# A change to a kernel

A Trainium2 kernel in raw Bass. Each change is traced through the code before it is run; then its result is given, and at the end why.

## The inputs

From the reference program:

~~~python
kernel_name = 'mk_seq_postln_d1_jaxref_r8_d602ba'
_drawn_inputs = setup_inputs
def setup_inputs(seed: int=0):
    np.random.seed(seed)
    _w = jnp.asarray
    def _L0_attn_setup():
        import jax, jax.numpy as jnp
        import numpy as np
        DIM = 128
        N_HEADS = 16
        B, T = (2, 256)
        key = jax.random.key(seed)
        ks = jax.random.split(key, 9)
        s = 1.0 / np.sqrt(DIM)
        return {'x': jax.random.normal(ks[0], (B, T, DIM), dtype=jnp.float32), 'Wq': jax.random.normal(ks[1], (DIM, DIM), dtype=jnp.float32) * s, 'bq': jnp.zeros((DIM,), dtype=jnp.float32), 'Wk': jax.random.normal(ks[2], (DIM, DIM), dtype=jnp.float32) * s, 'bk': jnp.zeros((DIM,), dtype=jnp.float32), 'Wv': jax.random.normal(ks[3], (DIM, DIM), dtype=jnp.float32) * s, 'bv': jnp.zeros((DIM,), dtype=jnp.float32), 'Wo': jax.random.normal(ks[4], (DIM, DIM), dtype=jnp.float32) * s, 'bo': jnp.zeros((DIM,), dtype=jnp.float32)}
    _L0_attn_in = _L0_attn_setup()
    def _L0_ffn_setup():
        import jax, jax.numpy as jnp
        import numpy as np
        B, S, D, E, F = (2, 128, 128, 14, 256)
        key = jax.random.key(seed)
        k0, k1, k2, k3 = jax.random.split(key, 4)
        h = jax.random.normal(k0, (B, S, D), jnp.float32)
        gate_w = jax.random.normal(k1, (E, D), jnp.float32) * 0.02
        w1 = jax.random.normal(k2, (E, D, F), jnp.float32) * (1.0 / np.sqrt(D).astype(np.float32))
        b1 = jnp.zeros((E, F), jnp.float32)
        w2 = jax.random.normal(k3, (E, F, D), jnp.float32) * (1.0 / np.sqrt(F).astype(np.float32))
        b2 = jnp.zeros((E, D), jnp.float32)
        return {'h': h, 'gate_w': gate_w, 'w1': w1, 'b1': b1, 'w2': w2, 'b2': b2}
    _L0_ffn_in = _L0_ffn_setup()
    _d = {'L0_attn_x': _L0_attn_in['x'], 'L0_attn_Wq': _L0_attn_in['Wq'], 'L0_attn_bq': _L0_attn_in['bq'], 'L0_attn_Wk': _L0_attn_in['Wk'], 'L0_attn_bk': _L0_attn_in['bk'], 'L0_attn_Wv': _L0_attn_in['Wv'], 'L0_attn_bv': _L0_attn_in['bv'], 'L0_attn_Wo': _L0_attn_in['Wo'], 'L0_attn_bo': _L0_attn_in['bo'], 'L0_ffn_gate_w': _L0_ffn_in['gate_w'], 'L0_ffn_w1': _L0_ffn_in['w1'], 'L0_ffn_b1': _L0_ffn_in['b1'], 'L0_ffn_w2': _L0_ffn_in['w2'], 'L0_ffn_b2': _L0_ffn_in['b2']}
    _x0 = _d['L0_attn_x']
    _d['L0_attn_x'] = jax.random.normal(jax.random.fold_in(jax.random.key(seed), 1), (8, 512, 128), dtype=_x0.dtype)
    del _x0
    return _d
def setup_inputs(seed=0):
    import zlib
    import numpy as np
    out = dict(_drawn_inputs(seed))
    spreads = {'L0_attn_bq': (0.0, 0.63),
     'L0_attn_bk': (0.0, 0.8),
     'L0_attn_bv': (0.0, 0.1),
     'L0_attn_bo': (0.0, 0.1),
     'L0_ffn_b1': (0.0, 0.348),
     'L0_ffn_b2': (0.0, 0.1)}
    factors = {}
    for name, (base, spread) in spreads.items():
        noise = np.random.default_rng([zlib.crc32(name.encode()), seed]).standard_normal(out[name].shape)
        drawn = base * np.exp(spread * noise) if base else spread * noise
        out[name] = jnp.asarray(drawn.astype(out[name].dtype))
    for name, factor in factors.items():
        out[name] = (out[name] * factor).astype(out[name].dtype)
    return out
~~~

## The kernel

This version passes the check below. Parts that the changes do not touch are left out, as marked.

~~~python
from contextlib import ExitStack
import concourse.bass as bass
from concourse import mybir
ALU = mybir.AluOpType
ACT = mybir.ActivationFunctionType
AX = mybir.AxisListType
F32 = mybir.dt.float32
F32R = mybir.dt.float32r
BF16 = mybir.dt.bfloat16
I32 = mybir.dt.int32
def post_ln_attention_moe(nc, x, xT, WqT, bq, WkT, bk, WvT, bv, WoT, bo, gateT, w1, b1T, w2, b2, out):
    B, T, D = x.shape
    P = 128
    H = 16
    HD = D // H
    NQ = T // P
    NG = H // 4
    E, _, F = w1.shape
    FC = F // P
    NTOK = B * T
    TILES = NTOK // P
    TOPK = 2
    REG = NTOK + P
    ROW = D + 4
    DUMP = E * REG
    STEP = 16
    LAG = 2
    LOOK = 4
    WR = 4
    B1_AT, W2_AT, B2_AT, WCOLS = F, F + FC, 2 * F + FC, 2 * F + FC + D
    FIN = 4
    NT = NTOK * TOPK // P + E - 1
    KNOWN = B - 2
    FULL = 32
    assert FULL <= (KNOWN * T * TOPK - E * (P - 1)) // P
    SCALE = 1.0 / float(D) ** 0.5
    EPS = 1e-5
    NEG = -1e30
    NBANK = 10
    NUNIT = 5
    EB = NQ * E
    with ExitStack() as ctx:
        def sb(name, shape, dt=F32):
            return ctx.enter_context(nc.sbuf_tensor(name, shape, dt))
        def sem(name):
            return ctx.enter_context(nc.semaphore(name))
        dq = nc.dram_tensor("dq", [H, HD, 8, T], BF16).ap()
        dk = nc.dram_tensor("dk", [2, H, HD, 8, T], BF16).ap()
        xs_dram = nc.dram_tensor("xs_dram", [DUMP + P, ROW], F32).ap()
        o_dram = nc.dram_tensor("o_dram", [TOPK * NTOK, D], F32).ap()
        ident = sb("ident", [P, P])
# ... lines 52 to 57 left out
        DG = D + E
# ... lines 59 to 73 left out
        kst = sb("kst", [P, NG, 2, 2, T], BF16)
# ... lines 75 to 79 left out
        TB = T // 32
# ... lines 81 to 93 left out
        x1s = [[sb(f"x1_{parity}_{choice}", [P, NQ, ROW]) for choice in ("first", "second")]
               for parity in ("even", "odd")]
# ... lines 96 to 118 left out
        rest = sb("rest", [P, 1])
        tabs_i = sb("tabs_i", [P, E], I32)
        first_free = sb("first_free", [1, E], I32)
        tile_no = sb("tile_no", [P, 1])
        tile_tab = sb("tile_tab", [P, 2])
        tile_ei = [sb(n, [2, P], I32) for n in ("tiles_first", "tiles_rest")]
        pad = sb("pad", [P, ROW])
        gw = sb("gw", [P, 6, TILES])
        xs = sb("xs", [P, STEP, ROW])
        xsT = sb("xsT", [P, 2, P])
        w_cur = sb("w_cur", [P, WR, WCOLS])
        hT_sb = sb("hT_sb", [P, 2, F])
        PICK = 8
        PICKS = ((0, 1, 2), (0, 2), (0, 4), (0,))
        PICK_OF = {("q", 1): (0, 0), ("q", 2): (1, 3), ("q", 3): (3, 4), ("k", 1): (0, 2), ("k", 2): (2, 1), ("k", 3): (3, 0)}
        picks = probs[:].rearrange("p u h t -> p (u h t)").bitcast(BF16)[:, 0:len(PICKS) * (PICK + 2 * P)].rearrange(
            "p (n x) -> p n x", n=len(PICKS))
        k_ones = sb("k_ones", [P, 1])
        y_sb = probs[:, 0, 0, 0:STEP * D].rearrange("p (n d) -> p n d", d=D)
        diag = probs[:].rearrange("p u h t -> p (u h t)")[:, STEP * D:(STEP + B * TOPK * NQ) * D].rearrange(
            "p (q k i w) -> p q k i w", q=B, k=TOPK, i=NQ)
# ... lines 140 to 146 left out
        psum = ctx.enter_context(nc.psum_tensor("psum", [P, 8, T], F32))
# ... lines 148 to 151 left out
        S = {n: sem(n) for n in """
# ... lines 153 to 167 left out
        ITEMS = ("m", "ot", "q", "k", "va", "vb", "on", "woa", "wob", "rk")
        filled = {n: sem(n + "_filled") for n in ITEMS if n not in ("ot", "on")}
        drained = {n: sem(n + "_drained") for n in ITEMS if n not in ("q", "k")}
# ... lines 171 to 177 left out
        MISC = {
# ... lines 179 to 181 left out
        PART_STEP = 2
        UNIT_AT = {1: 0, 3: 1, 5: 2, 7: 3, 9: 4}
        UNIT_PARTS = ([(0, 3, 0)], [(1, 3, 0)], [(0, 2, 0), (0, 0, 3 * P)], [(1, 2, 0), (1, 0, 3 * P)],
                      [(0, 1, 0), (1, 1, 2 * P)])
        M_AT = 3
        PV_AT = {6: (0,), 7: (1,), 9: (3, 2)}
        PV_MASKS = {0: 4, 1: 4, 3: 5, 2: 6}
        OT_AT = 0
        FOLD_AT = {0: 0, 3: 1, 6: 2}
        SHARED_AT = {(1, 4): "woa", (1, 6): "wob", (3, 9): "rk"}
        STATS_AT = {(1, 5): (0, 1), (1, 7): (2, 3)}
        AGGR_AT = (1, 8)
        LOGITS_AT = (2, 2)
        LN_AT = {(2, 6): (0, 1), (2, 8): (2, 3)}
        TOP_AT = {(2, 4): (0,), (2, 6): (1,), (2, 8): (2,), (3, 1): (3,), (3, 2): (4,), (3, 4): (5,), (3, 6): (6,)}
        RANK_AT = {(0, 1): (0,), (0, 3): (1,), (0, 5): (2,)}
        NTOP = 13
        LAST = {
# ... lines 200 to 207 left out
        TABLE_AT = ((2, 6), (3, 2), (3, 6), (3, 7))
        BIAS_AT = (0, 3)
        SCATTER_AT = {(0, 1): (0, 1), (1, 0): (2,), (1, 1): (3,), (2, 0): (4, 5), (2, 1): (6, 7)}
        def live(b):
            return 0 <= b < B
        def closing(b):
            return b == B - 1
        def misc_of(b):
            return LAST["misc"] if closing(b) else MISC
        def ahead(b, c, n):
            return b + (c + n) // NG, (c + n) % NG
        def owner(b, c, item):
            if item == "m":
                bb, cc = ahead(b, c, 1)
                return bb, cc, bb * NG + cc
            bb = b + {"q": 1, "k": 2, "va": 0, "vb": 0}.get(item, -1)
            return bb, None, bb
        ORDER = sorted(MISC)
        def before(b, c, k):
            n = ORDER.index((3, 9) if misc_of(b)[c, k] == "rk" else (c, k))
            bb = b
            for _ in range(3 * len(ORDER)):
                n -= 1
                if n < 0:
                    n, bb = len(ORDER) - 1, bb - 1
                item = MISC[ORDER[n]]
                ob, _, count = owner(bb, ORDER[n][0], item)
                if live(ob):
                    return item, count + 1
            return None
        def batches(body):
            for b in range(-1, B + 1):
                body(b, b % 2)
        def lookup(engine, row, top, j):
            at = j if j < FULL else j - FULL
            _, found = nc.values_load_multi_w_load_instructions(
                tile_ei[j >= FULL][row:row + 1, at:at + LOOK], engines=(engine,), min_val=0, max_val=top,
                skip_runtime_bounds_check_because="the table's entries are clamped as they are made")
            return found
        def y_bank(j):
            return psum[:, 4 + (j % 2 if j < FULL else j % 4), 0:D]
        TAIL = {
            "pe": {(0, 5): (0, 1), (0, 7): (2,), (0, 9): (3,), (1, 0): (4, 5), (1, 4): (6,),
                   (1, 6): (7, 8, 9, 10, 11)},
            "act": {(0, 5): (0, 1, 2, 3), (1, 0): (4, 5), (1, 4): (6, 7, 8), (2, 4): (9, 10), (3, 2): (11,)},
            "dve": {(0, 9): (4,), (1, 1): (5, 6), (1, 5): (7,), (1, 9): (8,), (2, 5): (9,), (2, 9): (10,),
                    (3, 3): (11,), (3, 7): (12,)}}
        DVE_AHEAD = 4
        SPREADS = ((0, 1), (2, 3), (4, 5), (6,), (7,))
        POOL_ADDS = {0: 0, 2: 0, 4: 1}
        TAIL_STEPS = {"pe": 12, "act": 12, "dve": 13}
        TABLE_STEP = 13
        TAKE_STEP = 16
        OUT_AHEAD = 4
        OUT_FIRST = 9
        FIRST_STEPS = 16
        TAB_STEPS = 13
        DIAG_FROM = 14
        def tile_live(j, count=NT):
            return 0 <= j < count
        def seg(g, j):
            h = g % 2
            at = {0: h * T, 1: 2 * T + h * T, 3: 2 * T + h * T + 3 * P, 2: 4 * T + h * 2 * P}[j]
            return at, T - P * j
        def pad_rows(eng, engine, first, end):
            eng.wait_ge(S["free_known"], 1)
            _, rows = nc.values_load_multi_w_load_instructions(
                first_free[0:1, first:end], engines=(engine,), min_val=0, max_val=DUMP,
                skip_runtime_bounds_check_because="a region holds every token and a tile more")
            for row in rows:
                eng.dma_start(xs_dram[bass.ds(row, P), :], pad[:]).then_inc(S["padded"], 16)
        block = ctx.enter_context(nc.Block())
        @block.sync
        def _(sp):
# ... lines 282 to 288 left out
            def load_weights():
                sp.dma_start(xTv_sb[:], xT[0]).then_inc(S["xTv_loaded"], 16)
                sp.dma_start(wv_sb[:, 0:D], WvT).then_inc(S["weights_loaded"], 16)
            def load_wo():
                for g in range(4):
                    for dst, src in ((wo_sb[32 * g:32 * g + 32, 0:D], WoT), (bv_sb[32 * g:32 * g + 32, :], bv)):
                        sp.dma_start(dst, src.rearrange("(c g d) n -> g c (d n)", c=NG, g=4)[g]
                                     ).then_inc(S["wo_loaded"], 16)
                sp.dma_start(bo_bc[:], bo.to_broadcast([P, D])).then_inc(S["wo_loaded"], 16)
            def load_biases():
                sp.dma_start(b1_sb[:], b1T).then_inc(S["experts_loaded"], 16)
                sp.dma_start(experts[:, :, B2_AT:WCOLS],
                             b2.to_broadcast([P, E * D]).rearrange("p (e d) -> p e d", e=E)
                             ).then_inc(S["experts_loaded"], 16)
            def load_experts(part):
                if part == 0:
                    sp.dma_start(experts[:, :, 0:F], w1.rearrange("e d f -> d e f")).then_inc(S["experts_loaded"], 16)
                else:
                    ch = part - 1
                    sp.dma_start(experts[:, :, W2_AT + P * ch:W2_AT + P * ch + D],
                                 w2.rearrange("e (c p) d -> c p e d", c=FC)[ch]).then_inc(S["experts_loaded"], 16)
            def load_stacks(b, c, odd):
                if b == 0 and c == 0:
                    return
                if not (b == 0):
                    sp.wait_ge(S["st_filled"], (b - 1) * NBANK * NG + (c + 1) * NBANK)
                sp.wait_ge(S["k_stored"], (b + 1) * 48)
                for h in range(2):
# ... lines 317 to 322 left out
            def store_part(b, name, n, odd):
                d = (dq if name == "q" else dk[odd]).rearrange("h d r t -> (h d) r t")
                if name == "q":
                    rows = {1: d[:, 0:3], 2: d[:, 3:6:2], 3: d[:, 4:5]}[n]
                else:
                    rows = {1: d[:, 2:5], 2: d[:, 1:6:4], 3: d[:, 0:1]}[n]
                sp.wait_ge(S[name + "_parts"], 3 * b + n)
                first = 4 * HD if b == 0 else 0
                sp.dma_start(rows[first:P], part[f"{name}_{n}"][first:P, :].unsqueeze(1).to_broadcast(
                    [P - first, rows.shape[1], T])).then_inc(S[name + "_stored"], 16)
            def store_parts(b, name, odd):
                if name == "q" or not (b == 1):
                    for cc in range(NG):
                        taken = b if name == "q" else b - 1
                        if cc == 0:
                            taken = taken - 1
                        if not (taken == 0):
                            sp.wait_ge(qk_loaded[cc], taken * 48)
                for n in (1, 2, 3):
                    store_part(b, name, n, odd)
            def load_tiles(first, end):
                for j in range(first, end):
                    if (j - first) % LOOK == 0:
                        found = lookup(mybir.EngineType.SP, 1, DUMP, j)
                    if j >= STEP:
                        sp.wait_ge(y_scattered[j % STEP], 16 * (j // STEP))
                    sp.dma_start(xs[:, j % STEP, :], xs_dram[bass.ds(found[(j - first) % LOOK], P), :]
                                 ).then_inc(xs_loaded[j % STEP], 16)
# ... lines 351 to 408 left out
            def load_results(q, rows, loaded):
                per = TOPK * len(rows)
                sp.dma_start(fin_o[:, q, rows[0]:rows[-1] + 1, :, :].rearrange("p i k d -> p (i k) d"),
                             o_dram[q * T * TOPK:(q + 1) * T * TOPK, :].rearrange("(p r) d -> p r d", p=P)
                             [:, TOPK * rows[0]:TOPK * rows[0] + per, :]).then_inc(loaded, 16)
            def store_results(q, rows):
                sp.dma_start(out[q].rearrange("(i p) d -> p i d", p=P)[:, rows[0]:rows[-1] + 1, :],
                             xr[:, q * T:(q + 1) * T].rearrange("p (i d) -> p i d", i=NQ)[:, rows[0]:rows[-1] + 1, :]
                             ).then_inc(out_stored, 16)
# ... lines 418 to 479 left out
            def reciprocal_spread(b):
                pool.wait_ge(S["aggr_ready"], NQ * (b + 1))
                pool.tensor_scalar(vpe[:], mv[:, :, 1], EPS, None, ALU.add).then_inc(S["vpe_ready"], 1)
                pool.tensor_scalar(moff[:], mv[:, :, 0], -1.0, None, ALU.mult).then_inc(S["moff_link"], 1)
                pool.wait_ge(S["vpe_ready"], b + 1)
                pool.tensor_tensor(rstd[:], vpe[:], mhalf[:], ALU.pow).then_inc(S["rstd_ready"], 1)
                pool.wait_ge(S["rstd_ready"], b + 1)
                pool.wait_ge(S["moff_link"], b + 1)
                pool.tensor_tensor(moff[:], moff[:], rstd[:], ALU.mult).then_inc(S["moff_ready"], 1)
# ... lines 489 to 521 left out
            def add_bias(b):
                pool.wait_ge(S["x_loaded"], 16 * (b + 1))
                if not (b == 0):
                    pool.wait_ge(drained["wob"], b)
                else:
                    pool.wait_ge(S["bo_folded"], 2)
                pool.tensor_tensor(xbo[:], xb[:], bo_bc[:].unsqueeze(1).to_broadcast([P, NQ, D]),
                                   ALU.add).then_inc(S["xbo_ready"], 1)
            def place_ids(b, odd):
                if not (b < 2):
                    pool.wait_ge(scattered[odd], (b - odd) * (NQ * TOPK * 8))
                if not (b == 0):
                    pool.wait_ge(S["slot_ready"], b)
                for k in range(TOPK):
                    pool.tensor_copy(x1s[odd][k][:, :, D:D + 1].bitcast(I32), slot[:, k, :].unsqueeze(2)
                                     ).then_inc(S["x1_ids"], 1)
                pool.wait_ge(S["x1_ids"], TOPK * (b + 1))
                pool.tensor_scalar(slot[:], slot[:], float(T * TOPK), None, ALU.add).then_inc(S["slot_ready"], 1)
            def send_rows(b, c, p, odd):
                at = LAST["scatter"] if closing(b) else SCATTER_AT
                if (c, p) in at and live(b - 2):
                    send(b - 2, odd, at[c, p])
            def send(b, odd, these):
                if 0 in these:
                    pool.wait_ge(S["pos_ready"], b + 1)
                    pool.wait_ge(S["x1_ids"], TOPK * (b + 1))
                    pool.wait_ge(S["x1b_ready"], b + 1)
                for n in these:
                    k, i = n // NQ, n % NQ
                    pool.indirect_dma_start(
                        xs_dram, bass.IndirectOffsetOnAxis(pos[:, odd, k, i:i + 1], 0), x1s[odd][k][:, i, :], None,
                        bounds_check=DUMP - 1).then_inc(scattered[odd], 16)
            def put_out(first, end):
                for j in range(first, end):
                    u = j % STEP
                    pool.wait_ge(S["y_copied"], j + 1)
                    pool.indirect_dma_start(
                        o_dram, bass.IndirectOffsetOnAxis(xs[:, u, D:D + 1].bitcast(I32), 0), y_sb[:, u, :], None,
                        bounds_check=TOPK * NTOK - 1, oob_is_err=False).then_inc(y_scattered[u], 16)
# ... lines 561 to 563 left out
            def add_rows(q):
                pool.wait_ge(S["clipped"], q + 1)
                rows = xr[:, q * T:(q + 1) * T]
                pool.tensor_tensor(rows, rows, fin[:, q % FIN, :], ALU.add).then_inc(S["residual_pool"], 1)
# ... lines 568 to 587 left out
        def _(act):
            def exp_bank(b, c, k):
                n = (b * NG + c) * NBANK + k
                act.wait_ge(S["st_filled"], n + 1)
                if k == 0 and not (b * NG + c < 2):
                    act.wait_ge(S["pv_filled"], b * NG + c - 1)
                p, kk = k // 5, k % 5
                act.activation(probs[:, c % 2, p, kk * T:(kk + 1) * T], ps_t[:, k % 2, :], ACT.Exp,
                               scale=SCALE).then_inc(S["exp_done"], 1)
            def take_part(b, name, n, bank):
                if n == 1:
                    act.wait_ge(filled[name], b + 1)
                    if b == 0:
                        act.wait_ge(S["const_loaded"], 64)
                    else:
                        act.wait_ge(S[name + "_stored"], b * 48)
                else:
                    act.wait_ge(S[name + "_left"], 2 * b + n - 1)
                act.activation(part[f"{name}_{n}"][:], bank, ACT.Identity,
                               bias=(bq_sb if name == "q" else bk_sb)[:, 0:1]).then_inc(S[name + "_parts"], 1)
            def keep_values(b, item, odd):
                first = 0 if item == "va" else 2
                halves = ps_m[:, 0:2 * DG].rearrange("p (i w) -> p i w", i=2)
                act.wait_ge(filled[item], b + 1)
                if b == 0:
                    act.wait_ge(S["const_ready"], 4)
                act.activation(vst[:, first:first + 2, :, 0:HD],
                               halves[:, :, 0:D].rearrange("p i (h d) -> p i h d", d=HD), ACT.Copy)
                act.activation(x_lg[:, odd, first:first + 2, :], halves[:, :, D:DG], ACT.Copy
                               ).then_inc(drained[item], 1)
            def layernorm_rows(b, rows, odd):
                if not (b < 2):
                    act.wait_ge(scattered[odd], (b - odd) * (NQ * TOPK * 8))
                    act.wait_ge(S["xr_copied"], 16 * (b - 1))
                act.wait_ge(S["moff_ready"], b + 1)
                for i in rows:
                    act.activation(x1s[odd][0][:, i, 0:D], y[:, i, :], ACT.Identity, bias=moff[:, i:i + 1],
                                   scale=rstd[:, i:i + 1]).then_inc(S["x1_ready"], 1)
            def body(b, odd):
                for c in range(NG):
                    for k in range(NBANK):
                        if k == M_AT + 1 and live(owner(b, c, "m")[0]):
                            _, oc, n = owner(b, c, "m")
                            act.wait_ge(filled["m"], n + 1)
                            if not (n < 2):
                                act.wait_ge(S["m_rows"], 32 * (n - 1))
                            act.activation(nmpart[:, oc % 2, :], ps_o[0:32, 0:P], ACT.Copy).then_inc(drained["m"], 1)
                        if k == M_AT + (1 if b == -1 else 3) and live(owner(b, c, "m")[0]):
                            _, oc, n = owner(b, c, "m")
                            act.wait_ge(drained["m"], n + 1)
                            for row in range(2):
                                act.dma_start(qst[6 + row:P:64, oc, :, :].rearrange("h e (i q) -> h e i q", i=NQ),
# ... lines 640 to 668 left out
            act.wait_ge(S["picks_ready"], 2 + sum(len(rows) for rows in PICKS) + 4)
            for e in range(2):
                act.wait_ge(S["picked"], 1 + e)
                act.activation(kst[0:64, 0, 0, e, :], psum[0:64, 5 + e, :], ACT.Identity, bias=k_ones[0:64, 0:1]
                               ).then_inc(S["stacked_act"], 1)
            act.wait_ge(S["picked"], 4)
            act.activation(qst[:, 0, 1, :], ps_t[:, 0, :], ACT.Copy).then_inc(S["stacked_act"], 1)
            def step(j):
                if tile_live(j):
                    u = j % STEP
                    act.wait_ge(S["xsT_filled"], j + 1)
                    if j >= 2:
                        act.wait_ge(S["h_filled"], j - 1)
                    act.activation(xsT[:, u % 2, :], psum[:, u % 2, 0:P], ACT.Copy).then_inc(S["xsT_copied"], 1)
                j -= 1
                if tile_live(j):
                    u = j % STEP
                    act.wait_ge(S["h_filled"], j + 1)
                    if j >= 2:
                        act.wait_ge(S["y_filled"], j - 1)
                    for ch in range(FC):
                        last = act.activation(hT_sb[:, u % 2, P * ch:P * ch + P], psum[:, 2 + u % 2, P * ch:P * ch + P],
                                              ACT.Gelu, bias=w_cur[:, u % WR, B1_AT + ch:B1_AT + ch + 1])
                    last.then_inc(S["gelu_done"], 1)
            batches(body)
            act.wait_ge(S["top_link"], NTOP * B)
            act.activation(lgm[:], lgm[:], ACT.Exp).then_inc(S["gate_exp"], 1)
            act.activation(dm[:], dm[:], ACT.Exp).then_inc(S["gate_exp"], 1)
            def diagonal(n):
                q, k, i = n // (TOPK * NQ), n // NQ % TOPK, n % NQ
                act.activation(diag[:, q, k, i, :], ident[:], ACT.Copy,
                               scale=gw[:, 4 + k, q * NQ + i:q * NQ + i + 1]).then_inc(S["diag_ready"], 1)
            for j in range(TAIL_STEPS["act"], NT + 1):
                step(j)
                if j == DIAG_FROM:
                    act.wait_ge(S["gate_link"], 8)
                if DIAG_FROM <= j < DIAG_FROM + B * TOPK * NQ:
                    diagonal(j - DIAG_FROM)
            for q in range(B):
                act.wait_ge(S["fin_off"], 1 + [q in these for these in SPREADS].index(True))
                for n in range(NQ):
                    rows = xr[:, q * T + P * n:q * T + P * n + P]
                    last = act.activation(rows, rows, ACT.Identity, bias=fin_off[:, q % 4, n:n + 1],
                                          scale=fin_rs[:, q % 4, n:n + 1])
                    if n % 2:
                        last.then_inc(S["fin_ready"], 1)
        @block.tensor
        def _(pe):
            def score_unit(b, c, u):
# ... lines 718 to 728 left out
                for h in range(2):
# ... lines 730 to 740 left out
                    pe.matmul(diag_blocks, bident[:], bmask[:, 0:diag_blocks.shape[1], :],
                              start=False, stop=True, skip_group_check=True).then_inc(S["s_filled"], 1)
            def score_bank(b, c, k):
                n = (b * NG + c) * NBANK + k
# ... lines 745 to 749 left out
                for g in (2 * pair, 2 * pair + 1):
                    for j in range(NQ):
                        at, w = seg(g, j)
                        if at // T == kk:
                            last = pe.matmul(ps_t[:, k % 2, at % T:at % T + w],
                                             kst[:, c, g % 2, pair, P * j:P * j + P],
                                             qst[:, c, pair, P * j:T], start=True, stop=True)
                last.then_inc(S["st_filled"], 1)
            def pv(b, c, tiles):
                n = b * NG + c
                pe.wait_ge(S["masked"], 6 * n + max(PV_MASKS[j] for j in tiles))
                if 0 in tiles:
                    pe.wait_ge(drained["vb"], b + 1)
                    if live(ahead(b, c, 2)[0]):
                        pe.wait_ge(drained["m"], n + 3)
                    else:
                        pe.wait_ge(drained["ot"], n)
                for j in tiles:
                    for g in range(4):
# ... lines 769 to 772 left out
                if 2 in tiles:
                    last.then_inc(S["pv_filled"], 1)
            def turn_maxima(b, c):
                n = b * NG + c
                pe.wait_ge(S["m_split"], n + 1)
                if not (n < 3):
                    pe.wait_ge(drained["ot"], n - 2)
                pe.matmul(ps_o[:, 0:P], nmq[:, c % 2, :], bident[:], start=True,
                          stop=True, skip_group_check=True).then_inc(filled["m"], 1)
            def project(b, name, bank):
                if b == 0:
                    pe.wait_ge(S["const_loaded"], 64)
                pe.wait_ge(S["xT_loaded"], 16 * (b + 1))
                pe.matmul(bank, (wq_sb if name == "q" else wk_sb)[:], xT_sb[:], start=True, stop=True,
                          skip_group_check=True).then_inc(filled[name], 1)
            def take_off(b, name, n, bank):
                if b == 0:
                    pe.wait_ge(S["masks_ready"], 2)
                pe.wait_ge(S[name + "_parts"], 3 * b + n)
                pe.matmul(bank, nident[:], part[f"{name}_{n}"][:], start=False, stop=True, skip_group_check=True
                          ).then_inc(S[name + "_left"], 1)
            def shared(b, c, k, item, odd):
# ... lines 795 to 822 left out
                if item == "rk":
# ... lines 824 to 828 left out
                    for i in range(NQ):
# ... lines 830 to 832 left out
                        last = pe.matmul(ps_m[:, EB:EB + E], ones[:], hotb[:, i, :], start=False, stop=(i == NQ - 1),
                                         skip_group_check=True)
                last.then_inc(filled[item], 1)
            def body(b, odd):
                for c in range(NG):
# ... lines 838 to 870 left out
            def turn_table(n):
                if n == 0:
                    pe.wait_ge(drained["rk"], B - 1)
                    pe.wait_ge(S["first_link"], FIRST_STEPS)
                else:
                    pe.wait_ge(drained["rk"], B)
                    pe.wait_ge(S["tab_link"], TAB_STEPS)
                pe.transpose(ps_m[0:2, 0:P], tile_tab[:], ident[:]).then_inc(S["tab_T"], 1)
            def centre_gate():
                pe.wait_ge(S["gate_loaded"], 16)
                pe.wait_ge(S["const_ready"], 1)
                pe.matmul(psum[:, 3, 0:E], mean_w[:], gate_sb[:], start=True, stop=True).then_inc(S["bias_means"], 1)
            def fold(part):
                if part == 0:
                    pe.wait_ge(drained["vb"], 1)
                    pe.wait_ge(S["wo_loaded"], 16 * 9)
                    pe.transpose(ps_m[:, 0:P], wo_sb[:, 0:D], ident[:])
                    pe.transpose(ps_m[:, P:2 * P], bo_bc[:], ident[:]).then_inc(S["w_turned"], 1)
                if part == 1:
                    pe.wait_ge(S["w_turned_out"], 1)
                    pe.wait_ge(S["gate_centred"], 1)
                    for n in range(2):
                        last = pe.matmul(ps_m[:, E * n:E * n + E], turned_w[:, n, :], wv_sb[:, D:DG],
                                         start=True, stop=True)
                    last.then_inc(S["gate_folded"], 1)
                if part == 2:
                    pe.wait_ge(S["wo_gated"], 1)
                    pe.wait_ge(S["lg_copied"], 1)
                    pe.wait_ge(S["bv_widened"], 1)
                    pe.matmul(ps_m[:, 0:DG], bv_wide[:], wo_sb[:], start=True, stop=True).then_inc(S["bias_means"], 1)
            def step(j):
                if tile_live(j):
                    r = j % STEP
                    pe.wait_ge(xs_loaded[r], 16 * (j // STEP + 1))
                    if j >= 2:
                        pe.wait_ge(S["xsT_copied"], j - 1)
                    else:
                        pe.wait_ge(S["s_reduced"], NUNIT * NG * B)
                        pe.wait_ge(S["experts_loaded"], 16 * 5)
                    pe.transpose(psum[:, r % 2, 0:P], xs[:, r, 0:D], ident[:]).then_inc(S["xsT_filled"], 1)
                j -= 1
                if tile_live(j):
                    u = j % STEP
                    pe.wait_ge(S["xsT_copied"], j + 1)
                    pe.wait_ge(S["w_copied"], j + 1)
                    if j >= 2:
                        pe.wait_ge(S["gelu_done"], j - 1)
                    for ch in range(FC):
                        last = pe.matmul(psum[:, 2 + u % 2, P * ch:P * ch + P], w_cur[:, u % WR, P * ch:P * ch + P],
                                         xsT[:, u % 2, :], start=True, stop=True)
                    last.then_inc(S["h_filled"], 1)
                j -= 1
                if tile_live(j):
                    u = j % STEP
                    pe.wait_ge(S["gelu_done"], j + 1)
                    if j < 2:
                        pe.wait_ge(S["exp_done"], NBANK * NG * B)
                    elif j < FULL + 2:
                        pe.wait_ge(S["y_copied"], j - 1)
                    elif j == FULL + 2:
                        pe.wait_ge(drained["ot"], NG * B)
                    elif j == FULL + 3:
                        pe.wait_ge(S["tables_ready"], 2)
                    if j >= FULL + 4:
                        pe.wait_ge(S["y_copied"], j - 3)
                    for ch in range(FC):
                        last = pe.matmul(y_bank(j), hT_sb[:, u % 2, P * ch:P * ch + P],
                                         w_cur[:, u % WR, W2_AT + P * ch:W2_AT + P * ch + D],
                                         start=(ch == 0), stop=(ch == FC - 1))
                    last.then_inc(S["y_filled"], 1)
            project(0, "k", ps_t[:, 0, :])
            project(0, "q", ps_m)
            def pick(name, n, e, bank):
                pe.wait_ge(S[name + "_parts"], n)
                which, row = PICK_OF[name, n]
                return pe.matmul(bank, picks[:, which, PICK + P * e - row:PICK + P * e - row + P],
                                 part[f"{name}_{n}"][:], start=(n == 1), stop=(n == 3))
# ... lines 948 to 954 left out
                pick("q", n, 0, psum[:, 2, :])
            centre_gate()
            for e in range(2):
                pick("k", 3, e, psum[:, 5 + e, :]).then_inc(S["picked"], 1)
            pick("q", 3, 0, psum[:, 2, :]).then_inc(S["picked"], 1)
            for n in (1, 2, 3):
                last = pick("q", n, 1, ps_t[:, 0, :])
            last.then_inc(S["picked"], 1)
            batches(body)
            for j in range(TAIL_STEPS["pe"], NT + LAG):
                if j == TABLE_STEP:
                    turn_table(1)
                step(j)
            pe.wait_ge(S["xr_copied"], 16 * B)
            pe.wait_ge(S["xsT_copied"], NT)
            pe.wait_ge(S["gelu_done"], NT)
            for q in range(B):
                if q == 4:
                    pe.wait_ge(S["y_copied"], NT)
                if q in (4, 6):
                    tile = NT - 4 if q == 4 else NT - 1
                    pe.wait_ge(y_scattered[tile % STEP], 16 * (tile // STEP + 1))
                for n in range(NQ):
                    pe.matmul(psum[:, q, P * n:P * n + P], ident[:], xr[:, q * T + P * n:q * T + P * n + P],
                              start=(n == 0), stop=False, skip_group_check=True)
            pe.wait_ge(S["diag_ready"], B * TOPK * NQ)
            for q in range(B):
                pe.wait_ge(o_loaded[q], 16)
                for n in range(NQ):
                    if (q, n) == (0, 2):
                        pe.wait_ge(o_loaded_rest, 16)
                    for k in range(TOPK):
                        last = pe.matmul(psum[:, q, P * n:P * n + P], diag[:, q, k, n, :], fin_o[:, q, n, k, :],
                                         start=False, stop=(k == TOPK - 1), skip_group_check=True)
                last.then_inc(S["summed"], 1)
        @block.vector
        def _(dve):
            def linker(s, base):
                n = [0]
                def link(ins):
                    n[0] += 1
                    ins.then_inc(s, 1)
                    dve.wait_ge(s, base + n[0])
                return link
# ... lines 999 to 1008 left out
            for h in range(2):
                dve.memset(kst[64 * h:64 * h + 64, :, 1 - h, :, :], 0.0).then_inc(S["st_zeroed"], 1)
            dve.memset(nmq[:], 0.0)
            dve.memset(ones[:], 1.0).then_inc(S["const_ready"], 1)
# ... lines 1013 to 1017 left out
            dve.wait_ge(S["bias_means"], 1)
            dve.tensor_tensor(wv_sb[:, D:DG], gate_sb[:], psum[:, 3, 0:E], ALU.subtract).then_inc(S["gate_centred"], 1)
            dve.wait_ge(S["picks_ready"], 2 + sum(len(rows) for rows in PICKS) + 4)
            dve.wait_ge(S["picked"], 1)
            dve.tensor_scalar(kst[64:P, 0, 1, 0, :], psum[64:P, 5, :], k_ones[64:P, 0:1], None, ALU.add
                              ).then_inc(S["stacked_dve"], 1)
            dve.wait_ge(S["picked"], 3)
            dve.tensor_copy(qst[:, 0, 0, :], psum[:, 2, :]).then_inc(S["stacked_dve"], 1)
            dve.wait_ge(S["picked"], 2)
            dve.tensor_scalar(kst[64:P, 0, 1, 1, :], psum[64:P, 6, :], k_ones[64:P, 0:1], None, ALU.add
# ... lines 1028 to 1074 left out
            def split_maxima(b, c):
                n = b * NG + c
                if not (n < 2):
                    dve.wait_ge(filled["m"], n - 1)
                dve.wait_ge(S["s_reduced"], NUNIT * (n + 1))
                dve.tensor_copy(nmq[:, c % 2, 0:16], nmax[:, c, :]).then_inc(S["m_high"], 1)
                dve.wait_ge(S["m_high"], n + 1)
                dve.tensor_tensor(nmq[:, c % 2, 16:32], nmax[:, c, :], nmq[:, c % 2, 0:16], ALU.subtract
                                  ).then_inc(S["m_split"], 1)
            def last_bias():
                dve.wait_ge(S["x_loaded"], 16 * B)
                dve.wait_ge(drained["wob"], B - 1)
                dve.tensor_tensor(xbo[:], xb[:], bo_bc[:].unsqueeze(1).to_broadcast([P, NQ, D]),
                                  ALU.add).then_inc(S["xbo_ready"], 1)
            def statistics(b, rows):
                dve.wait_ge(drained["woa" if rows[0] == 0 else "wob"], b + 1)
                for i in rows:
                    dve.bn_stats(st[:, i, :], y[:, i, :]).then_inc(S["stats_ready"], 1)
            def aggregates(b):
                for i in range(NQ):
                    dve.wait_ge(S["stats_ready"], NQ * b + i + 1)
                    dve.bn_aggr(mv[:, i, :], st[:, i, :]).then_inc(S["aggr_ready"], 1)
# ... lines 1097 to 1119 left out
            def logits_offset(b):
                dve.wait_ge(S["lg_link"], 4 * b + 2)
                dve.tensor_tensor(y_lg[:], y_lg[:], bo_lg[:].unsqueeze(1).to_broadcast([P, NQ, E]), ALU.add
                                  ).then_inc(S["lg_link"], 1)
            def logits(b):
                dve.wait_ge(S["lg_link"], 4 * b + 3)
                dve.wait_ge(S["rstd_ready"], b + 1)
                dve.tensor_tensor(lg[:], y_lg[:], bc(rstd[:]), ALU.mult).then_inc(S["lg_link"], 1)
            def bc(a):
                return a.unsqueeze(2).to_broadcast([P, NQ, E])
            def top_wait(b, n):
                dve.wait_ge(S["top_link"], NTOP * b + n)
# ... lines 1132 to 1164 left out
            def counts():
                return dve.tensor_tensor(tabs[:, 0, :], nxt[:], reg0[:], ALU.subtract)
            def tiles(table, last_part):
                rows_of, tiles_of = tabs[:, 0, :], tabs[:, 1, :]
                table(dve.tensor_scalar(rows_of, rows_of, 1.0 / P, last_part - 0.5 + 1.0 / 512, ALU.mult, ALU.add))
                table(dve.tensor_copy(tabs_i[:], rows_of))
                table(dve.tensor_copy(tiles_of, tabs_i[:]))
            def entries(table):
                passed, moved, upto, step_to = (tabs[:, n, :] for n in range(4))
                table(dve.tensor_scalar(passed, upto, tile_no[:, 0:1], None, ALU.is_le))
                table(dve.tensor_tensor(moved, passed, step_to, ALU.mult))
                table(dve.tensor_reduce(tile_tab[:], tabs[:, 0:2, :], AX.X, ALU.add))
            def clamps(table):
                table(dve.tensor_scalar(tile_tab[:, 0:1], tile_tab[:, 0:1], float(E - 1), float(WCOLS), ALU.min,
                                        ALU.mult))
                table(dve.tensor_scalar(tile_tab[:, 1:2], tile_tab[:, 1:2], float(DUMP), None, ALU.min))
            def first_table(part):
                tiles_of, upto, step_to = (tabs[:, n, :] for n in range(1, 4))
                if part == 0:
                    dve.wait_ge(S["iota_ready"], 8)
                    dve.wait_ge(drained["rk"], KNOWN)
                    dve.memset(unit[:], 1.0).then_inc(S["first_link"], 1)
                    counts().then_inc(S["first_link"], 1)
# ... lines 1188 to 1207 left out
            def second_table():
                dve.wait_ge(drained["rk"], B)
                dve.tensor_copy(first_free[:], nxt[0:1, :]).then_inc(S["free_known"], 1)
                table = linker(S["tab_link"], 0)
# ... lines 1212 to 1222 left out
            def take_table(n):
                dve.wait_ge(S["tab_T"], n + 1)
                dve.tensor_copy(tile_ei[n][:], ps_m[0:2, 0:P]).then_inc(S["tables_ready"], 1)
                dve.wait_ge(S["tables_ready"], n + 1)
            found = {}
            def step(j):
                if j == 0:
                    dve.wait_ge(S["bias_placed"], 1)
                    dve.wait_ge(S["experts_loaded"], 16 * 5)
                y_of = j - WR
                if tile_live(y_of):
                    if y_of == 0:
                        dve.wait_ge(S["pv_filled"], NG * B - 1)
                    dve.wait_ge(S["y_filled"], y_of + 1)
                    dve.tensor_tensor(y_sb[:, y_of % STEP, :], y_bank(y_of), w_cur[:, y_of % WR, B2_AT:WCOLS], ALU.add
                                      ).then_inc(S["y_copied"], 1)
                if tile_live(j):
                    if (j if j < FULL else j - FULL) % LOOK == 0:
                        found[j // LOOK] = lookup(mybir.EngineType.DVE, 0, (E - 1) * WCOLS, j)
                    if j >= WR:
                        dve.wait_ge(S["y_copied"], j - WR + 1)
                    dve.tensor_copy(w_cur[:, j % WR, :],
                                    experts[:].rearrange("p e f -> p (e f)")[:, bass.ds(found[j // LOOK][j % LOOK], WCOLS)]
                                    ).then_inc(S["w_copied"], 1)
            def gates():
                dve.wait_ge(S["gate_exp"], 2)
                gate = linker(S["gate_link"], 0)
                g = lambda n: gw[:, n, :]
                gate(dve.tensor_reduce(g(0), lgm[:].rearrange("p (t e) -> p t e", e=E), AX.X, ALU.add))
                gate(dve.reciprocal(g(1), g(0)))
                gate(dve.tensor_tensor(g(2), dm[:], g(1), ALU.mult))
                gate(dve.tensor_tensor(g(0), g(1), g(2), ALU.add))
                gate(dve.tensor_scalar(g(0), g(0), 1e-10, None, ALU.max))
                gate(dve.reciprocal(g(3), g(0)))
                gate(dve.tensor_tensor(g(4), g(1), g(3), ALU.mult))
                gate(dve.tensor_tensor(g(5), g(2), g(3), ALU.mult))
# ... lines 1259 to 1272 left out
            def body(b, odd):
                for c in range(NG):
                    if b == B - 2 and c == 1:
                        dve.wait_ge(S["experts_loaded"], 16 * 5)
                        dve.tensor_copy(experts[:, :, B1_AT:W2_AT], b1_sb[:]).then_inc(S["bias_placed"], 1)
                    sb_, sc_ = ahead(b, c, 2)
                    for k in range(NBANK):
# ... lines 1280 to 1357 left out
_NAMES = ['x', 'xT', 'WqT', 'bq', 'WkT', 'bk', 'WvT', 'bv', 'WoT', 'bo', 'gateT', 'w1', 'b1T', 'w2', 'b2']
def kernel(**inputs):
# ... lines 1360 to 1376 left out
    for name in _NAMES:
        v = _np.ascontiguousarray(laid[name])
        arrays[f"in_{name}"] = v
        args.append(nc.dram_tensor(f"in_{name}", v.shape, _mybir.dt.from_np(v.dtype), kind="ExternalInput").ap())
    out = nc.dram_tensor("out", laid['x'].shape, F32, kind="ExternalOutput").ap()
# ... lines 1382 to 1385 left out
~~~

## The check

Each version is built for the chip and then run in the instruction-level simulator with its race detector on. The run must end, and the outputs must be finite and agree with the reference within bounds. A version can fail by a data race, a semaphore race, a deadlock, NaN or inf, wrong values, a read of memory that it has not written, or a refusal by the build. The simulator fills memory that was never written with NaN and refuses most reads of bytes that still belong to an earlier tile.

## Change 1, to the kernel above

~~~diff
--- before.py
+++ after.py
@@ -24,9 +24,11 @@
     ROW = D + 4
     DUMP = E * REG
     STEP = 16
-    LAG = 2
+    HLAG, YLAG = 2, 4
+    RING = 4
     LOOK = 4
-    WR = 4
+    WR = 8
+    ADD_LAG = 4
     B1_AT, W2_AT, B2_AT, WCOLS = F, F + FC, 2 * F + FC, 2 * F + FC + D
     FIN = 4
     NT = NTOK * TOPK // P + E - 1
@@ -125,9 +127,9 @@
         pad = sb("pad", [P, ROW])
         gw = sb("gw", [P, 6, TILES])
         xs = sb("xs", [P, STEP, ROW])
-        xsT = sb("xsT", [P, 2, P])
-        w_cur = sb("w_cur", [P, WR, WCOLS])
-        hT_sb = sb("hT_sb", [P, 2, F])
+        xsT = sb("xsT", [P, RING, P])
+        w_cur = sb("w_cur", [P, WR // 2, WCOLS])
+        hT_sb = sb("hT_sb", [P, RING, F])
         PICK = 8
         PICKS = ((0, 1, 2), (0, 2), (0, 4), (0,))
         PICK_OF = {("q", 1): (0, 0), ("q", 2): (1, 3), ("q", 3): (3, 4), ("k", 1): (0, 2), ("k", 2): (2, 1), ("k", 3): (3, 0)}
@@ -244,8 +246,23 @@
                 tile_ei[j >= FULL][row:row + 1, at:at + LOOK], engines=(engine,), min_val=0, max_val=top,
                 skip_runtime_bounds_check_because="the table's entries are clamped as they are made")
             return found
+        w_more = kst[:].rearrange("p c h e t -> p (c h e t)").bitcast(F32)[:, 0:WR // 2 * WCOLS].rearrange(
+            "p (n w) -> p n w", w=WCOLS)
+        def expert(j):
+            n = j % WR
+            return w_cur[:, n, :] if n < WR // 2 else w_more[:, n - WR // 2, :]
         def y_bank(j):
-            return psum[:, 4 + (j % 2 if j < FULL else j % 4), 0:D]
+            return psum[:, 4 + j % 2, D * (j // 2 % 2):D * (j // 2 % 2) + D]
+        def turn_bank(j):
+            return psum[:, j % 2, P * (j // 2 % 2):P * (j // 2 % 2) + P]
+        def h_bank(j, ch):
+            at = F * (j // 2 % 2) + P * ch
+            return psum[:, 2 + j % 2, at:at + P]
+        def lags(engine, j):
+            return (1, 2) if j < TAIL_STEPS[engine] else (HLAG, YLAG)
+        def late(engine, j, n):
+            first = j - lags(engine, j)[n]
+            return first if j < TAIL_STEPS[engine] or first >= TAIL_STEPS[engine] - (1, 2)[n] else -1
         TAIL = {
             "pe": {(0, 5): (0, 1), (0, 7): (2,), (0, 9): (3,), (1, 0): (4, 5), (1, 4): (6,),
                    (1, 6): (7, 8, 9, 10, 11)},
@@ -675,20 +692,18 @@
             act.activation(qst[:, 0, 1, :], ps_t[:, 0, :], ACT.Copy).then_inc(S["stacked_act"], 1)
             def step(j):
                 if tile_live(j):
-                    u = j % STEP
                     act.wait_ge(S["xsT_filled"], j + 1)
-                    if j >= 2:
-                        act.wait_ge(S["h_filled"], j - 1)
-                    act.activation(xsT[:, u % 2, :], psum[:, u % 2, 0:P], ACT.Copy).then_inc(S["xsT_copied"], 1)
-                j -= 1
+                    if j >= RING:
+                        act.wait_ge(S["h_filled"], j - RING + 1)
+                    act.activation(xsT[:, j % RING, :], turn_bank(j), ACT.Copy).then_inc(S["xsT_copied"], 1)
+                j = late("act", j, 0)
                 if tile_live(j):
-                    u = j % STEP
                     act.wait_ge(S["h_filled"], j + 1)
-                    if j >= 2:
-                        act.wait_ge(S["y_filled"], j - 1)
+                    if j >= RING:
+                        act.wait_ge(S["y_filled"], j - RING + 1)
                     for ch in range(FC):
-                        last = act.activation(hT_sb[:, u % 2, P * ch:P * ch + P], psum[:, 2 + u % 2, P * ch:P * ch + P],
-                                              ACT.Gelu, bias=w_cur[:, u % WR, B1_AT + ch:B1_AT + ch + 1])
+                        last = act.activation(hT_sb[:, j % RING, P * ch:P * ch + P], h_bank(j, ch),
+                                              ACT.Gelu, bias=expert(j)[:, B1_AT + ch:B1_AT + ch + 1])
                     last.then_inc(S["gelu_done"], 1)
             batches(body)
             act.wait_ge(S["top_link"], NTOP * B)
@@ -698,7 +713,7 @@
                 q, k, i = n // (TOPK * NQ), n // NQ % TOPK, n % NQ
                 act.activation(diag[:, q, k, i, :], ident[:], ACT.Copy,
                                scale=gw[:, 4 + k, q * NQ + i:q * NQ + i + 1]).then_inc(S["diag_ready"], 1)
-            for j in range(TAIL_STEPS["act"], NT + 1):
+            for j in range(TAIL_STEPS["act"], NT + HLAG):
                 step(j)
                 if j == DIAG_FROM:
                     act.wait_ge(S["gate_link"], 8)
@@ -899,43 +914,34 @@
                     pe.wait_ge(S["bv_widened"], 1)
                     pe.matmul(ps_m[:, 0:DG], bv_wide[:], wo_sb[:], start=True, stop=True).then_inc(S["bias_means"], 1)
             def step(j):
+                first, second = late("pe", j, 0), late("pe", j, 1)
                 if tile_live(j):
                     r = j % STEP
                     pe.wait_ge(xs_loaded[r], 16 * (j // STEP + 1))
-                    if j >= 2:
-                        pe.wait_ge(S["xsT_copied"], j - 1)
-                    else:
+                    if j >= RING:
+                        pe.wait_ge(S["xsT_copied"], j - RING + 1)
+                    elif j < 2:
                         pe.wait_ge(S["s_reduced"], NUNIT * NG * B)
                         pe.wait_ge(S["experts_loaded"], 16 * 5)
-                    pe.transpose(psum[:, r % 2, 0:P], xs[:, r, 0:D], ident[:]).then_inc(S["xsT_filled"], 1)
-                j -= 1
-                if tile_live(j):
-                    u = j % STEP
-                    pe.wait_ge(S["xsT_copied"], j + 1)
-                    pe.wait_ge(S["w_copied"], j + 1)
-                    if j >= 2:
-                        pe.wait_ge(S["gelu_done"], j - 1)
+                    pe.transpose(turn_bank(j), xs[:, r, 0:D], ident[:]).then_inc(S["xsT_filled"], 1)
+                if tile_live(first):
+                    pe.wait_ge(S["xsT_copied"], first + 1)
+                    pe.wait_ge(S["w_copied"], first + 1)
+                    if first >= RING:
+                        pe.wait_ge(S["gelu_done"], first - RING + 1)
                     for ch in range(FC):
-                        last = pe.matmul(psum[:, 2 + u % 2, P * ch:P * ch + P], w_cur[:, u % WR, P * ch:P * ch + P],
-                                         xsT[:, u % 2, :], start=True, stop=True)
+                        last = pe.matmul(h_bank(first, ch), expert(first)[:, P * ch:P * ch + P],
+                                         xsT[:, first % RING, :], start=True, stop=True)
                     last.then_inc(S["h_filled"], 1)
-                j -= 1
-                if tile_live(j):
-                    u = j % STEP
-                    pe.wait_ge(S["gelu_done"], j + 1)
-                    if j < 2:
+                if tile_live(second):
+                    pe.wait_ge(S["gelu_done"], second + 1)
+                    if second < 2:
                         pe.wait_ge(S["exp_done"], NBANK * NG * B)
-                    elif j < FULL + 2:
-                        pe.wait_ge(S["y_copied"], j - 1)
-                    elif j == FULL + 2:
-                        pe.wait_ge(drained["ot"], NG * B)
-                    elif j == FULL + 3:
-                        pe.wait_ge(S["tables_ready"], 2)
-                    if j >= FULL + 4:
-                        pe.wait_ge(S["y_copied"], j - 3)
+                    if second >= RING:
+                        pe.wait_ge(S["y_copied"], second - RING + 1)
                     for ch in range(FC):
-                        last = pe.matmul(y_bank(j), hT_sb[:, u % 2, P * ch:P * ch + P],
-                                         w_cur[:, u % WR, W2_AT + P * ch:W2_AT + P * ch + D],
+                        last = pe.matmul(y_bank(second), hT_sb[:, second % RING, P * ch:P * ch + P],
+                                         expert(second)[:, W2_AT + P * ch:W2_AT + P * ch + D],
                                          start=(ch == 0), stop=(ch == FC - 1))
                     last.then_inc(S["y_filled"], 1)
             project(0, "k", ps_t[:, 0, :])
@@ -961,7 +967,7 @@
                 last = pick("q", n, 1, ps_t[:, 0, :])
             last.then_inc(S["picked"], 1)
             batches(body)
-            for j in range(TAIL_STEPS["pe"], NT + LAG):
+            for j in range(TAIL_STEPS["pe"], NT + YLAG):
                 if j == TABLE_STEP:
                     turn_table(1)
                 step(j)
@@ -1229,19 +1235,21 @@
                 if j == 0:
                     dve.wait_ge(S["bias_placed"], 1)
                     dve.wait_ge(S["experts_loaded"], 16 * 5)
-                y_of = j - WR
-                if tile_live(y_of):
+                y_of = j - (ADD_LAG if j < TAIL_STEPS["dve"] else WR)
+                if tile_live(y_of) and (j < TAIL_STEPS["dve"] or y_of >= TAIL_STEPS["dve"] - ADD_LAG):
                     if y_of == 0:
                         dve.wait_ge(S["pv_filled"], NG * B - 1)
                     dve.wait_ge(S["y_filled"], y_of + 1)
-                    dve.tensor_tensor(y_sb[:, y_of % STEP, :], y_bank(y_of), w_cur[:, y_of % WR, B2_AT:WCOLS], ALU.add
+                    dve.tensor_tensor(y_sb[:, y_of % STEP, :], y_bank(y_of), expert(y_of)[:, B2_AT:WCOLS], ALU.add
                                       ).then_inc(S["y_copied"], 1)
                 if tile_live(j):
                     if (j if j < FULL else j - FULL) % LOOK == 0:
                         found[j // LOOK] = lookup(mybir.EngineType.DVE, 0, (E - 1) * WCOLS, j)
                     if j >= WR:
                         dve.wait_ge(S["y_copied"], j - WR + 1)
-                    dve.tensor_copy(w_cur[:, j % WR, :],
+                    if j == WR // 2:
+                        dve.wait_ge(S["st_filled"], NBANK * NG * B)
+                    dve.tensor_copy(expert(j),
                                     experts[:].rearrange("p e f -> p (e f)")[:, bass.ds(found[j // LOOK][j % LOOK], WCOLS)]
                                     ).then_inc(S["w_copied"], 1)
             def gates():
~~~

### Trace

1. Hunks in order.
 - Constants: `LAG` becomes `HLAG, YLAG = 2, 4`; `RING = 4`; `WR` 4→8; `ADD_LAG = 4`.
 - Buffers: `xsT` and `hT_sb` go from 2 to 4 slots; `w_cur` keeps 4 slots.
 - Helpers: `w_more` views `kst` as 4 more slots; `expert(j)`. `y_bank` uses banks 4/5, column halves; `turn_bank` banks 0/1; `h_bank` banks 2/3; `lags`, `late`.
 - ACT step: waits on `h_filled` and `y_filled` move to distance 4; loop end `NT + HLAG`.
 - PE step: stages at `late(...)`; waits on `xsT_copied`, `gelu_done`, `y_copied` at distance 4; waits on `drained["ot"]` and `tables_ready` removed; loop end `NT + YLAG`.
 - DVE step: the add runs 4, later 8, tiles behind; a `st_filled` wait at j=4.

2. Sizes. B=8, T=512, E=14, F=256, so NT = 64+13 = 77 and WCOLS = 256+258+128 = 642. `w_more` needs 4·642 = 2568 fp32. `kst` holds 4·2·2·512 = 8192 bf16 = 4096 fp32, so the view fits. Growth is 1 KiB for `xsT` and 2 KiB for `hT_sb` per partition; the total cannot be formed from the printed lines.

3. Does the lag switch drop or repeat a tile? PE n=0: j=11 gives 10; j=12 gives 10, below 11, so -1; j=13 gives 11. PE n=1: j=11 gives 9; j=12 and 13 give -1; j=14 gives 10. The last PE step, 80, gives second 76. ACT: j=11 gives 10, j=13 gives 11, j=78 gives 76. DVE: j=12 adds tile 8, j=13..16 add nothing, j=17 adds 9. Each printed sequence covers its tiles once. The DVE loop's end is in unprinted lines.

4. Can `kst` bytes be overwritten too early? The first `w_more` write is `expert(4)`. `S["st_filled"]` must reach 10·4·8 = 320, the last score bank, and PE matmuls complete in program order. The step sits at (0,9) of `TAIL`, where the printed table places the end work, so the wait is attainable. `score_unit`, `load_stacks` and any alias in the unprinted declarations cannot be examined.

5. Expert ring reuse. Tile j overwrites tile j-8 after `y_copied >= j-7`. At j=8 the add of tile 4 has just gone in and the needed value is 1. At j=20 the add of tile 12 precedes the copy and gives 13, exactly j-7. `y_filled` for that tile follows both its matmul stages and its Gelu, so the slot's readers are finished.

6. Rings of `xsT` and `hT_sb`. ACT writes `xsT` slot j%4 after `h_filled >= j-3`, meaning tile j-4 was consumed. Gelu writes `hT_sb` after `y_filled >= j-3`, likewise. No byte is reused early.

7. Is there a circular wait? PE at j=20 has second=16 and needs `y_copied >= 13`, tile 12. DVE adds tile 12 at its step 20, before `expert(20)`, and needs only `y_filled` 13, from PE step 16. PE's first=18 needs `w_copied >= 19`, from DVE step 18. DVE step 17 needs tile 9, which PE finished at step 11. `xs` reuse: load 20 needs the scatter of tile 4, added at DVE step 8. These chains move forward.

8. Removed waits. Banks 6 and 7 are no longer used by `y_bank`, but the final matmuls write them. They follow `y_copied >= NT`; the DVE adds for tiles from 32 on come after the lookups of `tile_ei[1]`, which need `take_table(1)` and its self-wait. The second table needs `drained["rk"]` at B, downstream of the last output projection and so of the last `ot` drain. That chain partly runs through unprinted lines, and the printed part holds.

9. Diagonals: ACT runs j=12..78, and `j < 14+64` stops at n=63. `diag_ready` still reaches 64.

10. Accumulation groups. Y tiles j and j+2 share a bank, and `start` clears bits over the whole bank. PE issues both `ch` matmuls of one tile together, so no group is open when the next starts. Sums stay right.

11. Now banks between engines. The Trainium skill's PSUM page says two different engines on one bank and 32-partition quadrant at the same time collide even on disjoint columns, and that guarding must be by bank and quadrant. Take y: tile 12 is at bank 4, columns 0:128; tile 14 is `4 + 14 % 2` = 4, columns 128:256. PE at step 18 writes tile 14 after `gelu_done >= 15` and `y_copied >= 11`, i.e. tile 10 added. DVE reads tile 12 in its step 20, after `y_filled >= 13`. Does anything order PE's write of 14 against DVE's read of 12?

12. Candidates at PE step 18: `xs_loaded` for 18 needs the scatter of tile 2; `xsT_copied >= 17` and `w_copied >= 17` reach DVE step 16, which adds nothing. None reaches the add of tile 12. In the other direction, DVE waits for `y_filled >= 13`, not 15. The two are unordered; all 128 partitions are touched by both. The former code had `y_copied >= j-1` with two banks and `y_copied >= j-3` with four, excluding exactly this.

13. Does it also occur early? PE step 4 has second=2 in bank 4, with no `y_copied` wait because 2 < RING. DVE step 4 reads tile 0 from bank 4 after `y_filled >= 1`. PE's `w_copied >= 4` for first=3 comes from DVE step 3, before the add. Unordered here as well, so it is met early in the tail.

14. Turning banks: early, PE step j-1 waited for `xsT_copied >= j-1`, so the ACT copy of tile j-2 is complete before transpose j. At j=20 the previous step waited only for `xsT_copied >= 18`, tile 17; the copy of tile 18 from bank 0 is unordered with transpose 20 into bank 0. H banks: first=18 is written after `gelu_done >= 15` from step 19's second=15 at the latest, or 16 here; Gelu 16 reads bank 2 unordered with it.

15. Weighing. Byte-wise, rings, counts and lags close. What stands open is bank sharing between PE writes and DVE or ACT reads, first at y tiles 2 and 0, then in every late step. The outcome turns on the detector judging PSUM by bank; judged by bytes alone, the version would likely pass, with `w_more` over `kst` the riskiest access, closed by the `st_filled` wait. The forecast is a PSUM bank conflict reported as a data race.

Verdict before the run: it fails with a data race (chance of passing: 39 in 100).

### Result

The version failed with a data race.

~~~text
PsumBankConflict: PSUM bank conflict (core 0): PE WRITE(psum) and the earlier DVE READ(psum) both use PSUM bank 4, partitions 0-31, and nothing orders them: the earlier instruction is DVE instruction #687 and engine PE is only synchronized with DVE instructions through #683.
Prior Instruction I-9633 : DVE TensorTensor wait:S[y_filled]>=1 out=[dt.float32@probs_set:[[10240, 128], [1, 128]]] in=[dt.float32@psum_set+2048:[[4096, 128], [1, 128]], dt.float32@w_cur_set+514:[[2568, 128], [1, 128]]] op=AluOpType.add  update:S[y_copied]++1
Current Instruction I-7257 :  PE Matmult wait:S[gelu_done]>=3 out=[dt.float32@psum_set+2176:[[4096, 128], [1, 128]]] in=[dt.float32@w_cur_set+1542:[[2568, 128], [1, 128]], dt.float32@hT_sb_set+512:[[1024, 128], [1, 128]]] start_tensor_calc=True stop_tensor_calc=False tile_size=(128, 128) tile_position=(0, 0) 
~~~

## Trying a fix

Step 13 found it: the DVE TensorTensor with `y_filled`>=1 reads tile 0 in bank 4, and the PE Matmult with `gelu_done`>=3 writes tile 2 there, offset 2176 against 2048. Step 14's turning and h banks share the slip. All three PE waits must cover the tile two back.

~~~diff
--- before.py
+++ after.py
@@ -919,7 +919,7 @@
                     r = j % STEP
                     pe.wait_ge(xs_loaded[r], 16 * (j // STEP + 1))
-                    if j >= RING:
-                        pe.wait_ge(S["xsT_copied"], j - RING + 1)
-                    elif j < 2:
+                    if j >= 2:
+                        pe.wait_ge(S["xsT_copied"], j - 1)
+                    else:
                         pe.wait_ge(S["s_reduced"], NUNIT * NG * B)
                         pe.wait_ge(S["experts_loaded"], 16 * 5)
@@ -928,6 +928,6 @@
                     pe.wait_ge(S["xsT_copied"], first + 1)
                     pe.wait_ge(S["w_copied"], first + 1)
-                    if first >= RING:
-                        pe.wait_ge(S["gelu_done"], first - RING + 1)
+                    if first >= 2:
+                        pe.wait_ge(S["gelu_done"], first - 1)
                     for ch in range(FC):
                         last = pe.matmul(h_bank(first, ch), expert(first)[:, P * ch:P * ch + P],
@@ -938,6 +938,6 @@
                     if second < 2:
                         pe.wait_ge(S["exp_done"], NBANK * NG * B)
-                    if second >= RING:
-                        pe.wait_ge(S["y_copied"], second - RING + 1)
+                    if second >= 2:
+                        pe.wait_ge(S["y_copied"], second - 1)
                     for ch in range(FC):
                         last = pe.matmul(y_bank(second), hT_sb[:, second % RING, P * ch:P * ch + P],
~~~

Each bank's previous reader now finishes before PE writes that bank again. Late PE step j needs the add of tile j-6, at DVE step j+2, which needs only PE step j-2; the ACT waits reach step j-2. No cycle appears, and the early waits equal the old ones. The SBUF rings and lags remain. The main risk is an alias of `kst` or a DVE order in left-out lines. Chance of passing: 82 in 100.

The patched version passed the check.

The run confirms the three waits together, not each alone; only the y pair was ever reported, and the patched version was not run on a chip. The patch cures the fault with the order each shared bank needs. It gives up the distance-4 reuse of turning, h and y banks, so the column halves add no depth; the SBUF rings and lags stay. The forecast's DVE step j+2 fails at PE step 14: tile 8 is added at step 12. Its PE step j-2 fails at PE step 15: tile 9 was filled at PE step 11. Both come earlier than forecast, so no cycle follows.

## Why change 1 failed

The deciding rule, in the message and on the Trainium skill's PSUM page, counts bank and 32-partition quadrant, not bytes. Separate column halves protect nothing. Before the change, `S["y_copied"], j - 1` kept the two-bank phase in order.

A chip can be harmed: that page reports `PSUM_COLLISION` and mostly wrong read data when a TensorE write and a VectorE read overlap in time, even at disjoint columns. Whether they overlap in time here was not tried on a chip.

The trace in hindsight. Step 13 decided it; steps 11 and 12 found the same gap for tiles 14 and 12.

Step 14 is false in "`gelu_done >= 15` from step 19's second=15": that stage waits for `second + 1` = 16, while 15 is first=18's own wait. Gelu 16 still stays unordered, so its finding holds.

Step 15 is too wide in "in every late step". PE step 12 runs only transpose 12, and `xsT_copied >= 11` at step 11 (first=10) already puts the copy of tile 10 before it. From step 13 on, transposes lack that order.

The result settles step 15's doubt: the detector judges by bank. The patched version orders step 14's turning and h pairs through `S["xsT_copied"], j - 1` and `S["gelu_done"], first - 1`. Steps 4 and 8 rested partly on left-out lines.

To carry over. When a ring in PSUM is deepened by packing slots into halves of one bank and the reuse waits are relaxed to match, recheck every wait by bank and quadrant: a PE write to one half and another engine's access to the other half, in the same quadrant, must be ordered one way or the other. For the reuse of the same half here, the read must be finished before the write.
